# A change to a kernel

A Trainium2 kernel in raw Bass. Each change is traced through the code before it is run; then its result is given, and at the end why.

## The inputs

From the reference program:

~~~python
kernel_name = 'mk_decoder_preln_d2_seqx_r4_00b12f'
~~~

The reference program's inputs, by name, type and shape:

~~~text
x: float32 [16, 128, 512]
ctx_2048: float32 [16, 128, 512]
L0_attn_w_project: float32 [1536, 512]
L0_attn_w_out: float32 [512, 512]
L0_xattn_W_q: float32 [128, 512]
L0_xattn_W_kv: float32 [128, 1024]
L0_xattn_W_out: float32 [512, 128]
L0_xattn_b_out: float32 [128]
L0_ffn_w1: float32 [2048, 512]
L0_ffn_b1: float32 [2048]
L0_ffn_w2: float32 [512, 2048]
L0_ffn_b2: float32 [512]
L1_attn_Wqkv: float32 [512, 6144]
L1_attn_bqkv: float32 [6144]
L1_attn_Wout: float32 [2048, 512]
L1_attn_bout: float32 [512]
L1_xattn_Wq: float32 [512, 512]
L1_xattn_Wk: float32 [128, 512]
L1_xattn_Wv: float32 [128, 512]
L1_xattn_Wfc: float32 [512, 512]
L1_xattn_bfc: float32 [512]
L1_ffn_lut: float32 [16]
L1_ffn_gate_idx: int32 [1376, 512]
L1_ffn_up_idx: int32 [1376, 512]
L1_ffn_down_idx: int32 [512, 1376]
~~~

## The kernel

This version passes the check below. Parts that the changes do not touch are left out, as marked.

~~~python
from contextlib import ExitStack
import concourse.bass as bass
import concourse.mybir as mybir
import numpy as np
F32 = mybir.dt.float32
F32R = mybir.dt.float32r
BF16 = mybir.dt.bfloat16
I32 = mybir.dt.int32
ALU = mybir.AluOpType
ACT = mybir.ActivationFunctionType
AX = mybir.AxisListType
P = 128
BATCHES = 16
D = 512
KD = D // P
GB = 4
GROUPS = BATCHES // GB
# ... lines 18 to 23 stand in the diff
    def __enter__(self):
        return self
    def __exit__(self, *exc):
        self.ctx.__exit__(*exc)
# ... lines 28 to 30 left out
    def sb(self, name, shape, dt=F32):
        return self.ctx.enter_context(self.nc.sbuf_tensor(f"{self.name}_{name}", shape, dt))
    def bank(self, name, dt=F32):
        return self.ctx.enter_context(self.nc.psum_tensor(f"{self.name}_{name}", [P, 2048 // mybir.dt.size(dt)], dt))
    def sem(self, name):
        self.sems.append(self.nc.alloc_semaphore(f"{self.name}_{name}"))
        return self.sems[-1]
# ... lines 38 to 41 left out
def over_groups(eng, body):
    with eng.Fori(0, GROUPS - 1) as g:
        body(g, False)
    body(GROUPS - 1, True)
def make_identity(pool, ident, made, n=P):
# ... lines 47 to 50 left out
def layernorm(dve, nc, x, xn, tmp, n, chain, count, var_ready, rstd_ready, tiles=GB):
    ln_statistics(dve, x, tmp, chain, count, var_ready, tiles)
    return ln_apply(dve, x, xn, tmp, n, rstd_ready, tiles)
def ln_statistics(dve, x, tmp, chain, count, var_ready, tiles=GB):
    stats, moments, veps, rstd = tmp
    for j in range(tiles):
        last = dve.bn_stats(stats[:, j, :], x[:, j, :])
    last.then_inc(chain, 1)
    dve.wait_ge(chain, count + 1)
    dve.memset(veps[:, :], 0.0)
    for j in range(tiles):
        last = dve.bn_aggr(moments[:, j, :], stats[:, j, :])
    last.then_inc(chain, 1)
    dve.wait_ge(chain, count + 2)
    dve.tensor_scalar(veps[:, :], moments[:, :, 1], LN_EPS, None, ALU.add).then_inc(var_ready, 1)
def ln_apply(dve, x, xn, tmp, n, rstd_ready, tiles=GB):
    moments, rstd = tmp[1], tmp[3]
    dve.wait_ge(rstd_ready, n + 1)
    for j in range(tiles):
        last = dve.tensor_scalar(xn[:, j, :], x[:, j, :], moments[:, j, 0:1], rstd[:, j:j + 1],
                                 ALU.subtract, ALU.mult)
    return last
def ln_temps(st, tiles=GB, name="ln"):
# ... lines 74 to 78 left out
def short_attention(nc, name, x_in, x_out, wq_t, wk_t, wv_t, w_out_t, scale, causal, src_t=None, bias=None):
    E = 1 if src_t is None else 2
# ... lines 81 to 87 left out
    RING = 4
    uses = [("Q", m) for m in range(C)] + [("K", m) for m in range(KU)] + [("V", j) for j in range(GB)]
    y_after = {min((j + 1) * C * E + 2, U): [] for j in range(GB)}
    for j in range(GB):
        y_after[min((j + 1) * C * E + 2, U)].append(j)
# ... lines 93 to 95 left out
    uses += [("T", k) for k in range(KD)]
    at = {key: i for i, key in enumerate(uses)}
    WORK = len(uses)
    assert WORK % 2 == 0 and KD % 2 == 0
    x_g, out_g = grouped(x_in), grouped(x_out)
    with Stage(nc, name) as st:
# ... lines 102 to 117 left out
        src = xnT if E == 1 else st.sb("src", [P, KD, GT])
# ... lines 119 to 132 left out
        w_in, x_in_s, src_in, xres_in, stored = (st.sem(s) for s in ("w_in", "x_in", "src_in", "xres_in", "stored"))
        consts, made, hm_made = st.sem("consts"), st.sem("made"), st.sem("hm_made")
        chain, var_ready, rstd_ready, xn_ready = (st.sem(s) for s in ("chain", "var_ready", "rstd_ready", "xn_ready"))
        work_done = st.sem("work_done")
        work_free = [st.sem(f"work_free{i}") for i in range(2)]
        kbd_ready, scores_done, negmax_ready, exps_ready, rsum_ready, probs_ready, av_done = (
            st.sem(s) for s in ("kbd_ready", "scores_done", "negmax_ready", "exps_ready", "rsum_ready",
                                "probs_ready", "av_done"))
        o_by_act, o_by_dve, biased = (st.sem(s) for s in ("o_by_act", "o_by_dve", "biased"))
# ... lines 142 to 154 left out
        def _(sp):
            sp.sem_inc(stored, 16)
            sp.dma_start(x[:, :, :], x_g[0]).then_inc(x_in_s, 16)
            for w, dram in ((wq, wq_t), (wk, wk_t), (wv, wv_t), (wo, w_out_t)):
                sp.dma_start(w[:, :, :], dram.rearrange("(k p) n -> p k n", p=P)).then_inc(w_in, 16)
            if E == 2:
                sp.dma_start(src[:, :, :], src_t[0]).then_inc(src_in, 16)
            if bias is not None:
                sp.dma_start(bias_bc[:, :], bias.unsqueeze(0).broadcast_to([P, D])).then_inc(w_in, 16)
            def group(g, last):
                sp.dma_start(xres[:, :, :], x_g[g]).then_inc(xres_in, 16)
                if not last:
                    sp.wait_ge(xn_ready, g + 1)
                    sp.dma_start(x[:, :, :], x_g[g + 1]).then_inc(x_in_s, 16)
                    if E == 2:
                        filled(sp, g, ("V", GB - 1))
                        sp.dma_start(src[:, :, :], src_t[g + 1]).then_inc(src_in, 16)
                copied(sp, g, ("Y", GB - 1))
                sp.dma_start(out_g[g], y[:, :, :]).then_inc(stored, 16)
            over_groups(sp, group)
            sp.wait_ge(stored, 16 * GROUPS + 16)
        @block.gpsimd
        def _(pool):
            R = 32 // E
            pool.memset(minus_half[:, :], -0.5).then_inc(consts, 1)
            make_identity(pool, ident, made)
            pool.wait_ge(made, 2)
            pool.tensor_copy(identb[:, :], ident[:, :]).then_inc(consts, 1)
# ... lines 183 to 186 left out
            pool.affine_select(out=cmask[:, :, :], in_=cmask[:, :, :], compare_op=ALU.is_ge, fill=MASKED,
                               base=0, pattern=[[0, HB], [-1, P]], channel_multiplier=1).then_inc(consts, 1)
            pool.affine_select(out=hmask[:, :, :], in_=hmask[:, :, :], compare_op=ALU.is_ge, fill=0.0,
                               base=0, pattern=[[-R, E], [-32, HB]], channel_multiplier=1).then_inc(made, 1)
            for e in range(E):
                if E == 2:
                    pool.memset(vmask[:, e, :].rearrange("p (h f d) -> p h f d", f=E, d=R)[:, :, 1 - e, :],
                                0.0).then_inc(consts, 1)
# ... lines 195 to 199 left out
            def group(g, last):
                if bias is not None:
                    pool.wait_ge(w_in, 16 * 5)
                    pool.wait_ge(xres_in, (g + 1) * 16)
# ... lines 204 to 208 left out
                for u in range(U):
                    j, c, e = unit(u)
                    pool.wait_ge(scores_done, g * U + (u + 1))
                    pool.tensor_tensor(kbd[:, u % RING, :, :],
                                       kT[:, c if E == 1 else 0, j * P:(j + 1) * P].unsqueeze(1).broadcast_to([P, HB, P]),
                                       hmask[:, e, :].unsqueeze(2).broadcast_to([P, HB, P]),
                                       ALU.mult).then_inc(kbd_ready, 1)
# ... lines 216 to 219 left out
        def _(dve):
            dve.wait_ge(x_in_s, 16)
            dve.wait_ge(consts, 3 if E == 1 else 5)
            layernorm(dve, nc, x, xn, tmp, 0, chain, 0, var_ready, rstd_ready).then_inc(xn_ready, 1)
            def group(g, last):
# ... lines 225 to 231 left out
                for j in range(GB):
# ... lines 233 to 236 left out
                    else:
                        dve.tensor_tensor(v[:, j, :, :], bank[:, 0:VW].unsqueeze(1).broadcast_to([P, E, VW]),
                                          vmask[:, :, :], ALU.mult).then_inc(free, 1)
# ... lines 240 to 265 left out
                def residual(j):
                    bank, free = bank_of(("Y", j))
                    filled(dve, g, ("Y", j))
                    if j == 0:
                        dve.wait_ge(biased if bias is not None else xres_in, (g + 1) * (1 if bias is not None else 16))
                        dve.wait_ge(stored, g * 16 + 16)
                    dve.tensor_tensor(y[:, j, :], bank[:, :], xres[:, j, :], ALU.add).then_inc(free, 1)
                row_max(0)
                row_max(1)
                for s in range(U + 3):
# ... lines 276 to 285 left out
                    if s == U // 2 and not last:
                        dve.wait_ge(x_in_s, (g + 2) * 16)
# ... lines 288 to 290 left out
        def _(act):
            act.sem_inc(exps_ready, RING)
# ... lines 293 to 334 left out
        def _(pe):
            pe.sem_inc(scores_done, RING)
            pe.sem_inc(av_done, 2)
            pe.sem_inc(o_by_act, 2)
            pe.sem_inc(o_by_dve, 2)
            pe.sem_inc(work_free[0], 1)
            pe.sem_inc(work_free[1], 1)
# ... lines 342 to 362 left out
            pe.wait_ge(w_in, 16 * (4 if bias is None else 5))
            pe.wait_ge(consts, 3)
# ... lines 365 to 428 left out
def model_axis_attention(nc, x_in, ctx, wq, wkv, w_out, b_out, x_out):
    HEADS, DH = 8, 64
    T = D // P
    PAIRS = HEADS * DH // P
    U = HEADS * T
    LOOK, RING = 3, 4
# ... lines 435 to 437 left out
        made = [("V", s)] if s < T else []
# ... lines 439 to 449 left out
    with Stage(nc, "ma") as st:
# ... lines 451 to 475 left out
        w_in, x_in_s, ctx_in, xres_in, stored = (st.sem(s) for s in ("w_in", "x_in", "ctx_in", "xres_in", "stored"))
        consts, made = st.sem("consts"), st.sem("made")
# ... lines 478 to 499 left out
        def parts_of(use):
            kind, n = use[2]
# ... lines 502 to 551 left out
        def _(pool):
# ... lines 553 to 560 left out
            def batch(b, last):
                for u in range(U):
                    pool.wait_ge(rsum_ready, b * U + (u + 1))
                    r = u % RING
                    pool.tensor_tensor(probs[:, r, :], probs[:, r, :], rsum[:, r:r + 1].broadcast_to([P, D]),
                                       ALU.mult).then_inc(probs_ready, 1)
# ... lines 567 to 570 left out
        def _(dve):
            dve.wait_ge(x_in_s, 16)
# ... lines 573 to 588 left out
            def batch(b, last):
                for s in range(U):
# ... lines 591 to 597 left out
                    if s == LN_STEP and not last:
                        dve.wait_ge(x_in_s, (b + 2) * 16)
# ... lines 600 to 602 left out
                dve.wait_ge(xres_in, (b + 1) * 16)
                dve.wait_ge(stored, b * 16 + 16)
                dve.wait_ge(y_done, b + 1)
                dve.scalar_tensor_tensor(y[:, :], y_bank[:, :], bo[:, :], xres[:, :], ALU.add, ALU.add).then_inc(y_ready, 1)
            dve.wait_ge(w_in, 16 * 5)
            over_batches(dve, batch)
        @block.scalar
        def _(act):
            act.sem_inc(exps_ready, RING)
# ... lines 612 to 616 left out
            def head_out(b, h):
                act.wait_ge(av_done, b * HEADS + (h + 1 + 2))
# ... lines 619 to 635 left out
        def _(pe):
            pe.sem_inc(av_done, 2)
            pe.sem_inc(o_copied, 1)
            pe.sem_inc(y_ready, 1)
            pe.sem_inc(work_free[0], 1)
            pe.sem_inc(work_free[1], 1)
            pe.wait_ge(made, 2)
            pe.wait_ge(w_in, 16 * 5)
            pe.wait_ge(consts, 5)
# ... lines 645 to 648 left out
            def project(use):
                bank, (kind, n) = take(use), use[2]
                cols = slice(n * P, (n + 1) * P)
# ... lines 652 to 672 left out
            def attend(b, last, h):
                for t in (T - 2, T - 1):
                    copied(pe, (b, last, ("PT", h * T + t)))
                pe.wait_ge(o_copied, b * HEADS + (h + 1))
# ... lines 677 to 681 left out
            def output(b, h):
                pe.wait_ge(o_copied, b * HEADS + (h + 2))
# ... lines 684 to 715 left out
class Chain:
    def __init__(self, eng, sem):
        self.eng, self.sem, self.base, self.n = eng, sem, 0, 0
    def start(self, base):
        self.base, self.n = base, 0
    def link(self, ins):
        ins.then_inc(self.sem, 1)
        self.n += 1
        self.eng.wait_ge(self.sem, self.base + self.n)
def bit_mlp(nc, x_in, w1_t, b1, w2_t, b2, x_out):
    F = 4 * D
# ... lines 727 to 730 left out
    with Stage(nc, "bm") as st:
# ... lines 732 to 766 left out
        w1_in, w2_in, b_in, x_in_s, xres_in, stored = (st.sem(s) for s in ("w1_in", "w2_in", "b_in", "x_in", "xres_in", "stored"))
        consts, made = st.sem("consts"), st.sem("made")
        w1_sum, w2_sum, w_total, w_ready = (st.sem(s) for s in ("w1_sum", "w2_sum", "w_total", "w_ready"))
        chain_s, var_ready, rstd_ready, x_used = (st.sem(s) for s in ("chain", "var_ready", "rstd_ready", "x_used"))
        q1_ready, t1_done, t1_copied, h_done, h_ready, gelu_done = (
            st.sem(s) for s in ("q1_ready", "t1_done", "t1_copied", "h_done", "h_ready", "gelu_done"))
        shift_ready, u_ready, scale2_ready, t_ready, q2_ready, t2_done, t2_copied, y_done, y_ready, biased = (
            st.sem(s) for s in ("shift_ready", "u_ready", "scale2_ready", "t_ready", "q2_ready", "t2_done",
                                "t2_copied", "y_done", "y_ready", "biased"))
        t2_copied_a = st.sem("t2_copied_a")
# ... lines 777 to 782 left out
        def _(sp):
            sp.sem_inc(stored, 16)
            sp.dma_start(w1f[:, :, :], w1_t.rearrange("(k p) n -> p k n", p=P)).then_inc(w1_in, 16)
            sp.dma_start(x[:, :], x_in[0]).then_inc(x_in_s, 16)
            sp.dma_start(w2f[:, :, :], w2_t.rearrange("(k p) n -> p k n", p=P)).then_inc(w2_in, 16)
            sp.dma_start(b1_bc[:, :], b1.unsqueeze(0).broadcast_to([P, F])).then_inc(b_in, 16)
            sp.dma_start(b2_bc[:, :], b2.unsqueeze(0).broadcast_to([P, D])).then_inc(b_in, 16)
            def batch(b, last):
                sp.dma_start(xres[:, :], x_in[b]).then_inc(xres_in, 16)
                if not last:
                    sp.wait_ge(x_used, b + 1)
                    sp.dma_start(x[:, :], x_in[b + 1]).then_inc(x_in_s, 16)
                sp.wait_ge(y_ready, b + 2)
                sp.dma_start(x_out[b], y[:, :]).then_inc(stored, 16)
            over_batches(sp, batch)
            sp.wait_ge(stored, 16 * BATCHES + 16)
        @block.gpsimd
        def _(pool):
            pool.memset(minus_half[:, :], -0.5).then_inc(consts, 1)
            pool.memset(ones[:, :], 1.0).then_inc(consts, 1)
            pool.memset(round_c[:, :], ROUND).then_inc(consts, 1)
            make_identity(pool, ident, made)
            pool.wait_ge(made, 2)
            pool.tensor_copy(identb[:, :], ident[:, :]).then_inc(consts, 1)
            pool.wait_ge(consts, 4)
# ... lines 808 to 813 left out
            def batch(b, last):
                pool.wait_ge(xres_in, (b + 1) * 16)
                pool.tensor_tensor(xres[:, :], xres[:, :], b2_bc[:, :], ALU.add).then_inc(biased, 1)
# ... lines 817 to 822 left out
        def _(dve):
            ch = Chain(dve, chain_s)
            dve.wait_ge(w2_in, 16)
            dve.tensor_reduce(absum[:, 1:2], w2f[:, :, :], AX.XY, ALU.add, apply_absolute_value=True).then_inc(w2_sum, 1)
# ... lines 827 to 830 left out
            for i, (w, q) in enumerate(((w1f, w1q), (w2f, w2q))):
                ch.link(dve.tensor_scalar(w[:, :, :], w[:, :, :], winv[:, i:i + 1], ROUND, ALU.mult, ALU.add))
                ch.link(dve.tensor_scalar(w[:, :, :], w[:, :, :], ROUND + 1, ROUND - 1, ALU.min, ALU.max))
                dve.tensor_scalar(q[:, :, :], w[:, :, :], -ROUND, None, ALU.add).then_inc(w_ready, 1)
            prelude = ch.n
            def norm_moments(src_stats, moments, veps, n):
                dve.memset(veps[:, :], 0.0)
                ch.link(dve.bn_aggr(moments, src_stats))
                dve.tensor_scalar(veps[:, :], moments[:, 1:2], LN_EPS, None, ALU.add).then_inc(var_ready, 1)
                dve.wait_ge(rstd_ready, n)
            def scales(s, i):
                ch.link(dve.tensor_scalar(s[:, 0:1], s[:, 0:1], 1e-5, None, ALU.max))
                ch.link(dve.reciprocal(s[:, 1:2], s[:, 0:1]))
                ch.link(dve.tensor_scalar(s[:, 2:3], s[:, 1:2], 127.0, None, ALU.mult))
                return dve.tensor_scalar(s[:, 3:4], s[:, 0:1], wout[:, i:i + 1], None, ALU.mult)
            def front_a(n, base, norms):
                ch.start(base)
                dve.wait_ge(x_in_s, (n + 1) * 16)
                ch.link(dve.bn_stats(f_stats[:, 0, :], x[:, :]))
                norm_moments(f_stats[:, 0, :], f_mom[:, 0, :], f_veps, norms + 1)
                ins = dve.tensor_scalar(xn[:, :], x[:, :], f_mom[:, 0, 0:1], f_rstd[:, 0:1], ALU.subtract, ALU.mult)
                ins.then_inc(x_used, 1)
                dve.wait_ge(x_used, n + 1)
                ch.link(dve.bn_stats(f_stats[:, 0, :], xn[:, :]))
                norm_moments(f_stats[:, 0, :], f_mom[:, 0, :], f_veps, norms + 2)
                ch.link(dve.tensor_scalar(xn[:, :], xn[:, :], f_mom[:, 0, 0:1], f_rstd[:, 0:1], ALU.subtract, ALU.mult))
                ch.link(dve.tensor_reduce(scal1[:, 0:1], xn[:, :], AX.X, ALU.max, apply_absolute_value=True))
                ch.link(scales(scal1, 0))
                ch.link(dve.tensor_scalar(xn[:, :], xn[:, :], scal1[:, 2:3], ROUND, ALU.mult, ALU.add))
                ch.link(dve.tensor_scalar(xn[:, :], xn[:, :], ROUND + 127, ROUND - 128, ALU.min, ALU.max))
                dve.tensor_scalar(q1[:, :], xn[:, :], -ROUND, None, ALU.add).then_inc(q1_ready, 1)
                assert ch.n == LINKS_F, ch.n
            def front_b(n):
                for i in range(HB):
                    dve.wait_ge(h_done, n * HB + (i + 1))
                    cols = slice(i * D, (i + 1) * D)
                    dve.scalar_tensor_tensor(h[:, cols], h_bank[i][:, :], scal1[:, 3:4], b1_bc[:, cols],
                                             ALU.mult, ALU.add).then_inc(h_ready, 1)
            def back_a1(b, base):
# ... lines 870 to 873 left out
                ch.link(ins)
                norm_moments(g_stats[:, :, :], g_mom[:, :], g_veps, 3 * b + 3)
                ch.link(dve.tensor_tensor(shift[:, :], g_mom[:, 0:1], g_rstd[:, :], ALU.mult))
                dve.tensor_scalar(shift[:, :], shift[:, :], -1.0, None, ALU.mult).then_inc(shift_ready, 1)
            def back_a2(b):
                dve.wait_ge(u_ready, b + 1)
                ch.link(dve.tensor_reduce(scal2[:, 0:1], u[:, :], AX.X, ALU.max, apply_absolute_value=True))
                scales(scal2, 1).then_inc(scale2_ready, 1)
            def back_b(b):
                dve.wait_ge(t_ready, b + 1)
                ch.link(dve.tensor_scalar(u[:, :], u[:, :], ROUND + 127, ROUND - 128, ALU.min, ALU.max))
                dve.tensor_scalar(q2[:, :], u[:, :], -ROUND, None, ALU.add).then_inc(q2_ready, 1)
# ... lines 886 to 888 left out
            def batch(b, last):
# ... lines 890 to 899 left out
                assert done + ch.n == LINKS_B, (done, ch.n)
# ... lines 901 to 904 left out
                dve.wait_ge(stored, b * 16 + 16)
                dve.scalar_tensor_tensor(y[:, :], y_bank[:, :], scal2[:, 3:4], xres[:, :],
                                         ALU.mult, ALU.add).then_inc(y_ready, 1)
            over_batches(dve, batch)
        @block.scalar
        def _(act):
# ... lines 911 to 915 left out
            def gelu(n):
                for i in range(HB):
                    act.wait_ge(h_ready, n * HB + (i + 1))
                    cols = slice(i * D, (i + 1) * D)
                    act.activation(h[:, cols], h[:, cols], ACT.Gelu).then_inc(gelu_done, 1)
# ... lines 921 to 934 left out
            act.wait_ge(consts, 4)
            over_batches(act, batch)
        @block.tensor
        def _(pe):
            for credited in (q2_ready, t2_copied, t2_copied_a, y_ready):
                pe.sem_inc(credited, 1)
            pe.wait_ge(consts, 4)
# ... lines 942 to 961 left out
            def batch(b, last):
# ... lines 963 to 973 left out
                pe.wait_ge(t2_copied_a, b + 2)
                pe.wait_ge(y_ready, b + 1)
                for k in range(KF):
# ... lines 977 to 984 stand in the diff
        w = [st.sb(f"w{i}", [P, KD, 3 * DH]) for i in range(2)]
        bias = [st.sb(f"bias{i}", [P, 3]) for i in range(2)]
        wo = st.sb("wo", [P, HEADS, D])
# ... lines 988 to 1002 left out
        sums = st.sb("sums", [P, GB])
        rsum = st.sb("rsum", [P, GB])
        probs = st.sb("probs", [P, GB, P])
# ... lines 1006 to 1011 stand in the diff
        wo_in, x_in_s, xres_in, stored = (st.sem(s) for s in ("wo_in", "x_in", "xres_in", "stored"))
        consts, made = st.sem("consts"), st.sem("made")
        chain, var_ready, rstd_ready, xn_ready, xt_done, xt_copied = (
            st.sem(s) for s in ("chain", "var_ready", "rstd_ready", "xn_ready", "xt_done", "xt_copied"))
        q_done, k_done, v_done, vt_done, s_done, pt_done, o_done, y_done = (
            st.sem(s) for s in ("q_done", "k_done", "v_done", "vt_done", "s_done", "pt_done", "o_done", "y_done"))
        q_copied, k_copied, v_copied, vt_copied, pt_copied, o_copied, y_copied = (
# ... lines 1019 to 1033 stand in the diff
            def load_weights(h, parity):
                sp.dma_start(w[parity][:, :, :], w_heads[h]).then_inc(w_in[parity], 16)
                sp.dma_start(bias[parity][:, :], b_heads[h]).then_inc(w_in[parity], 16)
# ... lines 1037 to 1042 stand in the diff
                sp.dma_start(xres[:, :, :], x_g[g]).then_inc(xres_in, 16)
                if not last:
                    sp.wait_ge(xn_ready, g + 1)
                    sp.dma_start(x[:, :, :], x_g[g + 1]).then_inc(x_in_s, 16)
# ... lines 1047 to 1066 stand in the diff
            pool.tensor_copy(identb[:, :], ident[:, :]).then_inc(consts, 1)
            pool.memset(cmask[:, :, :], 0.0).then_inc(made, 1)
            pool.wait_ge(made, 3)
            pool.affine_select(out=cmask[:, :, :], in_=cmask[:, :, :], compare_op=ALU.is_ge, fill=MASKED,
# ... lines 1071 to 1081 stand in the diff
        @block.vector
# ... lines 1083 to 1090 stand in the diff
                                          AX.X, ALU.max, negate=True).then_inc(negmax_ready, 1)
                        dve.wait_ge(exps_ready, n)
                        dve.reciprocal(rsum[:, :], sums[:, :]).then_inc(rsum_ready, 1)
                        dve.wait_ge(rsum_ready, n)
                        for j in range(GB):
                            ins = dve.tensor_scalar(probs[:, j, :], probs[:, j, :], rsum[:, j:j + 1], None, ALU.mult)
                        ins.then_inc(probs_ready, 1)
                    if made:
                        dve.wait_ge(q_done, n + 1)
                        dve.tensor_scalar(qT[:, :], q_bank[:, :], bias[parity][:, 0:1], SCALE, ALU.add,
                                          ALU.mult).then_inc(q_copied, 1)
# ... lines 1102 to 1107 stand in the diff
                steps(dve, g, step)
                for j in range(GB):
                    dve.wait_ge(y_done, g * GB + (j + 1))
                    if j == 0:
                        dve.wait_ge(biased, g + 1)
                        dve.wait_ge(stored, g * 16 + 16)
                    dve.tensor_tensor(y[:, j, :], y_bank[:, :], xres[:, j, :], ALU.add).then_inc(y_copied, 1)
                    if j == 0 and not last:
                        dve.wait_ge(x_in_s, (g + 2) * 16)
# ... lines 1117 to 1119 left out
        def _(act):
            def xnT_out(g):
                for k in range(KD):
                    act.wait_ge(xt_done, g * KD + (k + 1))
# ... lines 1124 to 1130 stand in the diff
                            ins = act.activation(probs[:, j, :], s_bank[:, j * P:(j + 1) * P], ACT.Exp,
                                                 bias=negmax[:, j:j + 1], accum_out=sums[:, j:j + 1])
                        ins.then_inc(exps_ready, 1)
                    if made:
                        act.wait_ge(k_done, n + 1)
                        act.activation(kT[:, :], k_bank[:, :], ACT.Identity, bias=bias[parity][:, 1:2]).then_inc(k_copied, 1)
                    if attended:
                        act.wait_ge(o_done, n)
                        act.copy(oT[:, h - 1, :], o_bank[:, :]).then_inc(o_copied, 1)
                    if made:
                        act.wait_ge(v_done, n + 1)
                        act.activation(vT[:, :], v_bank[:, :], ACT.Identity, bias=bias[parity][:, 2:3]).then_inc(v_copied, 1)
                steps(act, g, step)
# ... lines 1144 to 1147 left out
        def _(pe):
            pe.sem_inc(y_copied, 1)
            pe.sem_inc(o_copied, 1)
# ... lines 1151 to 1160 left out
            pe.wait_ge(consts, 3)
            def group(g, last):
                pe.wait_ge(xt_copied, g * KD + KD)
                def project(bank, parity, part, done):
                    for k in range(KD):
# ... lines 1166 to 1172 stand in the diff
                        pe.matmul(s_bank[:, :], identb[:, :], cmask[:, :, :].rearrange("p j k -> p (j k)"), start=True, stop=False)
                        for j in range(GB):
                            cols = slice(j * P, (j + 1) * P)
                            ins = pe.matmul(s_bank[:, cols], qT[:, cols], kT[:, cols], start=False, stop=j == GB - 1)
                        ins.then_inc(s_done, 1)
                    if made:
                        pe.wait_ge(w_in[parity], (n - parity) * 16 + 32)
                        project(q_bank, parity, 0, q_done)
                    if attended:
                        pe.wait_ge(probs_ready, n)
                        for j in range(GB):
                            ins = pe.transpose(pt_bank[:, j * P:(j + 1) * P], probs[:, j, :], ident[:, :])
                        ins.then_inc(pt_done, 1)
                    if made:
                        project(k_bank, parity, 1, k_done)
                    if attended:
                        pe.wait_ge(vt_copied, n)
                        pe.wait_ge(pt_copied, n)
                        pe.wait_ge(o_copied, n)
                        for j in range(GB):
                            ins = pe.matmul(o_bank[:, j * P:(j + 1) * P], v[:, j, :], probsT[:, j, :], start=True, stop=True)
                        ins.then_inc(o_done, 1)
                    if made:
                        project(v_bank, parity, 2, v_done)
                        pe.wait_ge(v_copied, n + 1)
                        for j in range(GB):
                            ins = pe.transpose(vt_bank[:, j * P:(j + 1) * P], vT[:, j * P:(j + 1) * P], ident[:, :])
                        ins.then_inc(vt_done, 1)
                steps(pe, g, step)
                pe.wait_ge(o_copied, g * HEADS + (HEADS + 1))
                pe.wait_ge(wo_in, 32)
                for j in range(GB):
                    pe.wait_ge(y_copied, g * GB + (j + 1))
                    for k in range(HEADS):
                        ins = pe.matmul(y_bank[:, :], oT[:, k, j * P:(j + 1) * P], wo[:, k, :], start=k == 0, stop=k == HEADS - 1)
                    ins.then_inc(y_done, 1)
# ... lines 1209 to 1228 stand in the diff
        x = st.sb("x", [P, GB, D])
        xn = st.sb("xn", [P, GB, D])
        xres = st.sb("xres", [P, GB, D])
        xnT = st.sb("xnT", [P, KD, GT])
        act_gate = st.sb("act_gate", [P, 2, GT])
        hT = st.sb("hT", [P, M, GT])
        y = st.sb("y", [P, GB, D])
        g_bank = [st.bank(f"g{i}") for i in range(2)]
# ... lines 1237 to 1268 stand in the diff
                    sp.wait_ge(xn_ready, g + 1)
                    sp.dma_start(x[:, :, :], x_g[g + 1]).then_inc(x_in_s, 16)
                sp.wait_ge(y_copied, g * GB + (GB + 2))
                sp.dma_start(out_g[g], y[:, :, :]).then_inc(stored, 16)
            over_groups(sp, group)
            sp.wait_ge(stored, 16 * GROUPS + 16)
        @block.gpsimd
        def _(pool):
            pool.memset(minus_half[:, :], -0.5).then_inc(consts, 1)
            make_identity(pool, ident, made)
            pool.wait_ge(consts, 1)
            rstd_step(pool, tmp, minus_half, 0, var_ready, rstd_ready)
            def group(g, last):
                if not last:
                    rstd_step(pool, tmp, minus_half, g + 1, var_ready, rstd_ready)
# ... lines 1284 to 1302 stand in the diff
                for m in range(M):
                    rows = P if m < M - 1 else TAIL
                    dve.wait_ge(silu_done, g * M + (m + 1))
                    dve.wait_ge(up_done, g * M + (m + 1))
                    dve.tensor_tensor(hT[0:rows, m, :], u_bank[m % 2][0:rows, :], act_gate[0:rows, m % 2, :],
                                      ALU.mult).then_inc(h_ready, 1)
                for j in range(GB):
                    dve.wait_ge(y_done, g * GB + (j + 1))
                    if j == 0:
                        dve.wait_ge(xres_in, (g + 1) * 16)
                        dve.wait_ge(stored, g * 16 + 16)
                    dve.tensor_tensor(y[:, j, :], y_bank[j % 2][:, :], xres[:, j, :], ALU.add).then_inc(y_copied, 1)
                    if j == 0 and not last:
                        dve.wait_ge(x_in_s, (g + 2) * 16)
# ... lines 1317 to 1319 left out
        def _(act):
# ... lines 1321 to 1325 left out
            def group(g, last):
                for m in range(M):
                    rows = P if m < M - 1 else TAIL
                    act.wait_ge(gate_done, g * M + (m + 1))
                    act.wait_ge(h_ready, g * M + (m if m else 1))
                    act.activation(act_gate[0:rows, m % 2, :], g_bank[m % 2][0:rows, :], ACT.Silu).then_inc(silu_done, 1)
# ... lines 1332 to 1335 left out
        def _(pe):
            pe.sem_inc(y_copied, 2)
            pe.sem_inc(h_ready, 1)
            pe.wait_ge(made, 2)
            def transposed_xn(g):
                pe.wait_ge(xn_ready, g + 1)
                for k in range(KD):
                    pe.wait_ge(xt_copied, g * KD + k)
                    for j in range(GB):
# ... lines 1345 to 1351 stand in the diff
                    rows = P if m < M - 1 else TAIL
                    pe.wait_ge(h_ready, g * M + (m if m else 1))
                    for bank, w, done in ((g_bank, wg, gate_done), (u_bank, wu, up_done)):
                        for k in range(KD):
                            ins = pe.matmul(bank[m % 2][0:rows, :], w[:, k, m * P:m * P + rows], xnT[:, k, :],
# ... lines 1357 to 1362 stand in the diff
                        rows = P if m < M - 1 else TAIL
                        ins = pe.matmul(y_bank[j % 2][:, :], hT[0:rows, m, j * P:(j + 1) * P], wd[0:rows, m, :],
                                        start=m == 0, stop=m == M - 1)
                    ins.then_inc(y_done, 1)
                if not last:
                    transposed_xn(g + 1)
            over_groups(pe, group)
def layout(inputs):
    a = {n: np.asarray(v) for n, v in inputs.items()}
# ... lines 1372 to 1377 stand in the diff
        "ma_wq": c(a["L0_xattn_W_q"]), "ma_wkv": c(a["L0_xattn_W_kv"]), "ma_w_out": c(a["L0_xattn_W_out"]), "ma_b_out": c(a["L0_xattn_b_out"]),
        "bm_w1_t": c(a["L0_ffn_w1"].T), "bm_b1": c(a["L0_ffn_b1"]), "bm_w2_t": c(a["L0_ffn_w2"].T), "bm_b2": c(a["L0_ffn_b2"]),
# ... lines 1380 to 1386 stand in the diff
STAGES = [
    lambda nc, a, x, y: short_attention(nc, "sa", x, y, a["sa_w_proj_t"][:, 0:D], a["sa_w_proj_t"][:, D:2 * D],
# ... lines 1389 to 1400 stand in the diff
        after = out if last else nc.dram_tensor(f"stream{n}", [BATCHES, P, D], F32, kind="Internal").ap()
        stage(nc, a, stream, after)
        stream = after
def kernel(**inputs):
# ... lines 1405 to 1409 left out
    aps = {n[3:]: nc.dram_tensor(n, a.shape, _mybir.dt.from_np(a.dtype), kind="ExternalInput").ap() for n, a in arrays.items()}
    out = nc.dram_tensor("out_0_dram", (BATCHES, P, D), F32, kind="ExternalOutput").ap()
    build(nc, aps, out)
    return _run(nc, [arrays], core_ids=[0]).results[0]["out_0_dram"]
~~~

## The check

Each version is built for the chip and then run in the instruction-level simulator with its race detector on. The run must end, and the outputs must be finite and agree with the reference within bounds. A version can fail by a data race, a semaphore race, a deadlock, NaN or inf, wrong values, a read of memory that it has not written, or a refusal by the build. The simulator fills memory that was never written with NaN and refuses most reads of bytes that still belong to an earlier tile.

## Change 1, to the kernel above

~~~diff
--- before.py
+++ after.py
@@ -18,6 +18,14 @@
 GT = GB * P
 LN_EPS = 1e-5
 MASKED = -1e30
+HIDDEN = 1376
+HIDDEN_TILES = -(-HIDDEN // P)
+ENTRIES = 16
+GATE_AT, UP_AT, DOWN_AT = 0, KD * HIDDEN, 2 * KD * HIDDEN
+ROW = DOWN_AT + HIDDEN_TILES * D
+SLICES = 32
+SLICE = ROW // SLICES
+assert SLICE * SLICES == ROW
 class Stage:
     def __init__(self, nc, name):
         self.nc, self.name, self.ctx, self.sems = nc, name, ExitStack(), []
@@ -977,8 +985,11 @@
                     ins = pe.matmul(y_bank[:, :], q2T[:, k, :], w2q[:, k, :], start=k == 0, stop=k == KF - 1)
                 ins.then_inc(y_done, 1)
             over_batches(pe, batch)
-def self_attention_128(nc, x_in, w_heads, b_heads, w_out, b_out, x_out):
+def self_attention_128(nc, x_in, w_heads, b_heads, w_out, b_out, x_out, lut, indices, looked_up):
     HEADS, DH = 16, P
+    HALF = ENTRIES // 2
+    SUMS = 7
+    assert SLICES == GROUPS * HEADS // 2
     SCALE = DH ** -0.5
     x_g, out_g = grouped(x_in), grouped(x_out)
     with Stage(nc, "sb") as st:
@@ -1006,6 +1017,11 @@
         probsT = st.sb("probsT", [P, GB, P])
         oT = st.sb("oT", [P, HEADS, GT])
         y = st.sb("y", [P, GB, D])
+        table = st.sb("table", [P, ENTRIES])
+        idx = st.sb("idx", [P, SLICE], I32)
+        terms = st.sb("terms", [P, HALF, SLICE])
+        first_half = st.sb("first_half", [P, SLICE])
+        found = st.sb("found", [P, SLICE])
         q_bank, k_bank, v_bank, vt_bank, s_bank, pt_bank, o_bank, y_bank = (
             st.bank(n) for n in ("bq", "bk", "bv", "bvt", "bs", "bpt", "bo", "by"))
         w_in = [st.sem(f"w_in{i}") for i in range(2)]
@@ -1019,15 +1035,17 @@
             st.sem(s) for s in ("q_copied", "k_copied", "v_copied", "vt_copied", "pt_copied", "o_copied", "y_copied"))
         negmax_ready, exps_ready, rsum_ready, probs_ready, biased = (
             st.sem(s) for s in ("negmax_ready", "exps_ready", "rsum_ready", "probs_ready", "biased"))
+        table_in, idx_in, terms_made, sums_made, found_stored = (
+            st.sem(s) for s in ("table_in", "idx_in", "terms_made", "sums_made", "found_stored"))
         block = st.block()
         def steps(eng, g, step):
-            n0 = g * HEADS
-            step(n0, 0, 0, True, False)
+            n0, s0 = g * HEADS, g * (HEADS // 2)
+            step(n0, 0, 0, True, False, None)
             with eng.Fori(0, HEADS // 2 - 1) as i:
-                step(n0 + 2 * i + 1, 2 * i + 1, 1, True, True)
-                step(n0 + 2 * i + 2, 2 * i + 2, 0, True, True)
-            step(n0 + HEADS - 1, HEADS - 1, 1, True, True)
-            step(n0 + HEADS, HEADS, 0, False, True)
+                step(n0 + 2 * i + 1, 2 * i + 1, 1, True, True, (s0 + i, 0))
+                step(n0 + 2 * i + 2, 2 * i + 2, 0, True, True, (s0 + i, 1))
+            step(n0 + HEADS - 1, HEADS - 1, 1, True, True, (s0 + (HEADS // 2 - 1), 0))
+            step(n0 + HEADS, HEADS, 0, False, True, (s0 + (HEADS // 2 - 1), 1))
         @block.sync
         def _(sp):
             sp.sem_inc(stored, 16)
@@ -1037,6 +1055,8 @@
             sp.dma_start(x[:, :, :], x_g[0]).then_inc(x_in_s, 16)
             load_weights(0, 0)
             load_weights(1, 1)
+            sp.dma_start(table[:, :], lut.unsqueeze(0).broadcast_to([P, ENTRIES])).then_inc(table_in, 16)
+            sp.dma_start(idx[:, :], indices[0]).then_inc(idx_in, 16)
             sp.dma_start(wo[:, :, :], w_out.rearrange("(k p) n -> p k n", p=P)).then_inc(wo_in, 16)
             sp.dma_start(bias_bc[:, :], b_out.unsqueeze(0).broadcast_to([P, D])).then_inc(wo_in, 16)
             def group(g, last):
@@ -1047,20 +1067,31 @@
                 def used(h):
                     sp.wait_ge(v_copied, g * HEADS + h + 1)
                     sp.wait_ge(q_copied, g * HEADS + h + 1)
+                def lookup(n, final):
+                    if not final:
+                        sp.wait_ge(terms_made, 2 * n + 2)
+                        sp.dma_start(idx[:, :], indices[n + 1]).then_inc(idx_in, 16)
+                    sp.wait_ge(sums_made, SUMS * n + (SUMS + 1))
+                    sp.dma_start(looked_up[n], found[:, :]).then_inc(found_stored, 16)
                 with sp.Fori(0, HEADS // 2 - 1) as i:
                     for p in range(2):
                         used(2 * i + p)
                         load_weights(2 * i + (p + 2), p)
+                    lookup(g * (HEADS // 2) + i, False)
                 if not last:
                     for p in range(2):
                         used(HEADS - 2 + p)
                         load_weights(p, p)
+                lookup(g * (HEADS // 2) + (HEADS // 2 - 1), last)
                 sp.wait_ge(y_copied, g * GB + (GB + 1))
                 sp.dma_start(out_g[g], y[:, :, :]).then_inc(stored, 16)
             over_groups(sp, group)
             sp.wait_ge(stored, 16 * GROUPS + 16)
+            sp.wait_ge(found_stored, 16 * SLICES + 16)
         @block.gpsimd
         def _(pool):
+            pool.sem_inc(sums_made, 1)
+            pool.sem_inc(found_stored, 16)
             pool.memset(minus_half[:, :], -0.5).then_inc(consts, 1)
             make_identity(pool, ident, made)
             pool.wait_ge(made, 2)
@@ -1071,11 +1102,29 @@
                                base=0, pattern=[[0, GB], [-1, P]], channel_multiplier=1).then_inc(consts, 1)
             rstd_step(pool, tmp, minus_half, 0, var_ready, rstd_ready)
             pool.wait_ge(wo_in, 32)
+            def add(n, count, out, left, right):
+                if count % 3:
+                    pool.wait_ge(sums_made, SUMS * n + (count + 1))
+                pool.tensor_tensor(out, left, right, ALU.add).then_inc(sums_made, 1)
+            def halve(n, count, out):
+                add(n, count, terms[:, 0:4, :], terms[:, 0:4, :], terms[:, 4:8, :])
+                add(n, count + 1, terms[:, 0:2, :], terms[:, 0:2, :], terms[:, 2:4, :])
+                add(n, count + 2, out, terms[:, 0, :], terms[:, 1, :])
+            def lookup(n):
+                pool.wait_ge(terms_made, 2 * n + 1)
+                halve(n, 0, first_half[:, :])
+                pool.wait_ge(terms_made, 2 * n + 2)
+                halve(n, 3, terms[:, 0, :])
+                pool.wait_ge(found_stored, n * 16 + 16)
+                pool.wait_ge(sums_made, SUMS * n + SUMS)
+                pool.tensor_tensor(found[:, :], first_half[:, :], terms[:, 0, :], ALU.add).then_inc(sums_made, 1)
             def group(g, last):
                 pool.wait_ge(xres_in, (g + 1) * 16)
                 for j in range(GB):
                     ins = pool.tensor_tensor(xres[:, j, :], xres[:, j, :], bias_bc[:, :], ALU.add)
                 ins.then_inc(biased, 1)
+                with pool.Fori(0, HEADS // 2) as i:
+                    lookup(g * (HEADS // 2) + i)
                 if not last:
                     rstd_step(pool, tmp, minus_half, g + 1, var_ready, rstd_ready)
             over_groups(pool, group)
@@ -1083,8 +1132,18 @@
         def _(dve):
             dve.wait_ge(x_in_s, 16)
             layernorm(dve, nc, x, xn, tmp, 0, chain, 0, var_ready, rstd_ready).then_inc(xn_ready, 1)
+            dve.wait_ge(table_in, 16)
+            def make_terms(n, half):
+                if half == 0:
+                    dve.wait_ge(idx_in, n * 16 + 16)
+                dve.wait_ge(sums_made, SUMS * n + (1 if half == 0 else 1 + SUMS // 2))
+                for j in range(HALF):
+                    entry = half * HALF + j
+                    ins = dve.tensor_scalar(terms[:, j, :], idx[:, :], float(entry), table[:, entry:entry + 1],
+                                            ALU.is_equal, ALU.mult)
+                ins.then_inc(terms_made, 1)
             def group(g, last):
-                def step(n, h, parity, made, attended):
+                def step(n, h, parity, made, attended, part):
                     if attended:
                         dve.wait_ge(s_done, n)
                         dve.tensor_reduce(negmax[:, :], s_bank[:, :].rearrange("p (j k) -> p j k", j=GB),
@@ -1102,6 +1161,7 @@
                     if attended:
                         dve.wait_ge(pt_done, n)
                         dve.tensor_copy(probsT[:, :, :].rearrange("p j q -> p (j q)"), pt_bank[:, :]).then_inc(pt_copied, 1)
+                        make_terms(*part)
                     if made:
                         dve.wait_ge(vt_done, n + 1)
                         dve.tensor_copy(v[:, :, :].rearrange("p j d -> p (j d)"), vt_bank[:, :]).then_inc(vt_copied, 1)
@@ -1124,7 +1184,7 @@
                     act.copy(xnT[:, k, :], y_bank[:, :]).then_inc(xt_copied, 1)
             xnT_out(0)
             def group(g, last):
-                def step(n, h, parity, made, attended):
+                def step(n, h, parity, made, attended, part):
                     if attended:
                         act.wait_ge(negmax_ready, n)
                         for j in range(GB):
@@ -1166,7 +1226,7 @@
                         ins = pe.matmul(bank[:, :], w[parity][:, k, part * DH:(part + 1) * DH], xnT[:, k, :],
                                         start=k == 0, stop=k == KD - 1)
                     ins.then_inc(done, 1)
-                def step(n, h, parity, made, attended):
+                def step(n, h, parity, made, attended, part):
                     if attended:
                         pe.wait_ge(q_copied, n)
                         pe.wait_ge(k_copied, n)
@@ -1209,20 +1269,15 @@
                 if not last:
                     transposed_xn(g + 1)
             over_groups(pe, group)
-def table_mlp(nc, x_in, lut, gate_t, up_t, down_t, x_out):
-    F = 1376
-    M = -(-F // P)
+def table_mlp(nc, x_in, looked_up, x_out):
+    F, M = HIDDEN, HIDDEN_TILES
     TAIL = F - (M - 1) * P
-    ENTRIES = 16
-    RING = 3
     x_g, out_g = grouped(x_in), grouped(x_out)
     with Stage(nc, "tm") as st:
-        table = st.sb("table", [P, ENTRIES])
-        idx = [st.sb(f"idx{i}", [P, 4 * D], I32) for i in range(RING)]
-        term = st.sb("term", [P, 4 * D])
-        wg = st.sb("wg", [P, KD, F])
-        wu = st.sb("wu", [P, KD, F])
-        wd = st.sb("wd", [P, M, D])
+        row = st.sb("row", [P, ROW])
+        wg = row[:, GATE_AT:UP_AT].rearrange("p (k n) -> p k n", k=KD)
+        wu = row[:, UP_AT:DOWN_AT].rearrange("p (k n) -> p k n", k=KD)
+        wd = row[:, DOWN_AT:ROW].rearrange("p (m n) -> p m n", m=M)
         ident = st.sb("ident", [P, P])
         minus_half = st.sb("minus_half", [P, GB])
         tmp = ln_temps(st)
@@ -1237,32 +1292,21 @@
         u_bank = [st.bank(f"u{i}") for i in range(2)]
         y_bank = [st.bank(f"y{i}") for i in range(2)]
         xt_bank = st.bank("xt")
-        table_in, x_in_s, xres_in, stored = (st.sem(s) for s in ("table_in", "x_in", "xres_in", "stored"))
-        idx_in = [st.sem(f"idx_in{i}") for i in range(RING)]
-        consts, made, term_done, looked_up = (st.sem(s) for s in ("consts", "made", "term_done", "looked_up"))
+        w_in, x_in_s, xres_in, stored = (st.sem(s) for s in ("w_in", "x_in", "xres_in", "stored"))
+        consts, made = st.sem("consts"), st.sem("made")
         chain, var_ready, rstd_ready, xn_ready, xt_done, xt_copied = (
             st.sem(s) for s in ("chain", "var_ready", "rstd_ready", "xn_ready", "xt_done", "xt_copied"))
         gate_done, up_done, silu_done, h_ready, y_done, y_copied = (
             st.sem(s) for s in ("gate_done", "up_done", "silu_done", "h_ready", "y_done", "y_copied"))
+        WEIGHT_LOADS = [(0, 11), (11, DOWN_AT // SLICE + 1), (DOWN_AT // SLICE + 1, 27), (27, SLICES)]
         block = st.block()
-        gate_v, up_v = (t.rearrange("(k p) n -> p k n", p=P) for t in (gate_t, up_t))
-        down_v = down_t[0:(M - 1) * P, :].rearrange("(k p) n -> p k n", p=P)
-        chunks = [(P, F, v[:, k, :], w[:, k, :]) for v, w in ((gate_v, wg), (up_v, wu)) for k in range(KD)]
-        for k0, k1 in ((0, 3), (3, 6), (6, M - 1)):
-            chunks.append((P, (k1 - k0) * D, down_v[:, k0:k1, :], wd[:, k0:k1, :]))
-        chunks.append((TAIL, D, down_t[(M - 1) * P:F, :], wd[0:TAIL, M - 1, :]))
-        def like(ap, w):
-            return ap if len(w.shape) == 2 else ap.rearrange("p (k n) -> p k n", n=D)
         @block.sync
         def _(sp):
             sp.sem_inc(stored, 16)
-            sp.dma_start(table[:, :], lut.unsqueeze(0).broadcast_to([P, ENTRIES])).then_inc(table_in, 16)
-            for c, (rows, cols, src, w) in enumerate(chunks):
-                if c >= RING:
-                    sp.wait_ge(looked_up, c - RING + 1)
-                sp.dma_start(like(idx[c % RING][0:rows, 0:cols], w), src).then_inc(idx_in[c % RING], 16)
-                if c == 0:
-                    sp.dma_start(x[:, :, :], x_g[0]).then_inc(x_in_s, 16)
+            sp.dma_start(x[:, :, :], x_g[0]).then_inc(x_in_s, 16)
+            for s0, s1 in WEIGHT_LOADS:
+                sp.dma_start(row[:, s0 * SLICE:s1 * SLICE].rearrange("p (s n) -> p s n", n=SLICE),
+                             looked_up[s0:s1].rearrange("s p n -> p s n")).then_inc(w_in, 16)
             def group(g, last):
                 sp.dma_start(xres[:, :, :], x_g[g]).then_inc(xres_in, 16)
                 if not last:
@@ -1284,19 +1328,6 @@
             over_groups(pool, group)
         @block.vector
         def _(dve):
-            terms = Chain(dve, term_done)
-            dve.wait_ge(table_in, 16)
-            for c, (rows, cols, src, w) in enumerate(chunks):
-                dve.wait_ge(idx_in[c % RING], 16 * (c // RING + 1))
-                i_ap, t_ap = (like(b[0:rows, 0:cols], w) for b in (idx[c % RING], term))
-                for j in range(ENTRIES):
-                    ins = dve.tensor_scalar(w if j == 0 else t_ap, i_ap, float(j), table[0:rows, j:j + 1], ALU.is_equal, ALU.mult)
-                    terms.link(ins)
-                    if j:
-                        ins = dve.tensor_tensor(w, w, t_ap, ALU.add)
-                        if j < ENTRIES - 1:
-                            terms.link(ins)
-                ins.then_inc(looked_up, 1)
             dve.wait_ge(x_in_s, 16)
             layernorm(dve, nc, x, xn, tmp, 0, chain, 0, var_ready, rstd_ready).then_inc(xn_ready, 1)
             def group(g, last):
@@ -1345,7 +1376,7 @@
                         ins = pe.transpose(xt_bank[:, j * P:(j + 1) * P], xn[:, j, k * P:(k + 1) * P], ident[:, :])
                     ins.then_inc(xt_done, 1)
             transposed_xn(0)
-            pe.wait_ge(looked_up, len(chunks))
+            pe.wait_ge(w_in, 16 * 2)
             def group(g, last):
                 pe.wait_ge(xt_copied, g * KD + KD)
                 for m in range(M):
@@ -1357,6 +1388,7 @@
                                             start=k == 0, stop=k == KD - 1)
                         ins.then_inc(done, 1)
                 pe.wait_ge(h_ready, g * M + (M + 1))
+                pe.wait_ge(w_in, 16 * len(WEIGHT_LOADS))
                 for j in range(GB):
                     pe.wait_ge(y_copied, g * GB + (j + 1))
                     for m in range(M):
@@ -1372,6 +1404,9 @@
     c = np.ascontiguousarray
     ctx_t = c(a["ctx_2048"].reshape(GROUPS, GT, KD, P).transpose(0, 3, 2, 1))
     heads = lambda w: c(w.reshape(w.shape[0], 8, 4, 16).transpose(0, 2, 1, 3).reshape(w.shape[0], D))
+    gate, up, down = (a[f"L1_ffn_{n}_idx"].T for n in ("gate", "up", "down"))
+    down = np.pad(down, ((0, HIDDEN_TILES * P - HIDDEN), (0, 0)))
+    indices = np.concatenate([w.reshape(-1, P, w.shape[1]).transpose(1, 0, 2).reshape(P, -1) for w in (gate, up, down)], axis=1)
     return {
         "x": c(a["x"]), "ctx": c(a["ctx_2048"]), "ctx_t": ctx_t,
         "sa_w_proj_t": c(a["L0_attn_w_project"].T), "sa_w_out_t": c(a["L0_attn_w_out"].T),
@@ -1380,7 +1415,7 @@
         "sb_w_heads": c(a["L1_attn_Wqkv"].reshape(KD, P, 3, 16, P).transpose(3, 1, 0, 2, 4).reshape(16, P, KD, 3 * P)),
         "sb_b_heads": c(a["L1_attn_bqkv"].reshape(3, 16, P).transpose(1, 2, 0)),
         "sb_w_out": c(a["L1_attn_Wout"]), "sb_b_out": c(a["L1_attn_bout"]),
-        "tm_lut": c(a["L1_ffn_lut"]), "tm_gate_t": c(a["L1_ffn_gate_idx"].T), "tm_up_t": c(a["L1_ffn_up_idx"].T), "tm_down_t": c(a["L1_ffn_down_idx"].T),
+        "tm_lut": c(a["L1_ffn_lut"]), "tm_indices": c(indices.reshape(P, SLICES, SLICE).transpose(1, 0, 2)),
         "gq_wq_t": heads(c(a["L1_xattn_Wq"].T)), "gq_wk_t": c(a["L1_xattn_Wk"].T), "gq_wv_t": c(a["L1_xattn_Wv"].T),
         "gq_w_out_t": c(heads(a["L1_xattn_Wfc"]).T), "gq_b_out": c(a["L1_xattn_bfc"]),
     }
@@ -1389,12 +1424,14 @@
                                         a["sa_w_proj_t"][:, 2 * D:3 * D], a["sa_w_out_t"], 32 ** -0.5, True),
     lambda nc, a, x, y: model_axis_attention(nc, x, a["ctx"], a["ma_wq"], a["ma_wkv"], a["ma_w_out"], a["ma_b_out"], y),
     lambda nc, a, x, y: bit_mlp(nc, x, a["bm_w1_t"], a["bm_b1"], a["bm_w2_t"], a["bm_b2"], y),
-    lambda nc, a, x, y: self_attention_128(nc, x, a["sb_w_heads"], a["sb_b_heads"], a["sb_w_out"], a["sb_b_out"], y),
+    lambda nc, a, x, y: self_attention_128(nc, x, a["sb_w_heads"], a["sb_b_heads"], a["sb_w_out"], a["sb_b_out"], y,
+                                           a["tm_lut"], a["tm_indices"], a["looked_up"]),
     lambda nc, a, x, y: short_attention(nc, "gq", x, y, a["gq_wq_t"], a["gq_wk_t"], a["gq_wv_t"], a["gq_w_out_t"],
                                         16 ** -0.5, False, a["ctx_t"], a["gq_b_out"]),
-    lambda nc, a, x, y: table_mlp(nc, x, a["tm_lut"], a["tm_gate_t"], a["tm_up_t"], a["tm_down_t"], y),
+    lambda nc, a, x, y: table_mlp(nc, x, a["looked_up"], y),
 ]
 def build(nc, a, out):
+    a = dict(a, looked_up=nc.dram_tensor("looked_up", [SLICES, P, SLICE], F32, kind="Internal").ap())
     stream = a["x"]
     for n, stage in enumerate(STAGES):
         last = n == len(STAGES) - 1
~~~

### Trace

1. The diff in order.
- Constants: `HIDDEN`, `ENTRIES`, `ROW`, `SLICES`, `SLICE`.
- `self_attention_128`: new arguments; `HALF` = 8, `SUMS` = 7; buffers `table`, `idx`, `terms`, `first_half`, `found`; semaphores `table_in`, `idx_in`, `terms_made`, `sums_made`, `found_stored`; `steps` passes a sixth argument.
- sync: table and first index load, `lookup` per pair of heads, a final wait.
- gpsimd: two credits, a tree of adds, a `Fori` of 8 lookups.
- vector: `make_terms` after the `pt_copied` copy. scalar and tensor: signature only.
- `table_mlp`: one `row` buffer with three views, four loads on one semaphore `w_in`, lookup removed, PE waits at 32 and at 64.
- `layout`, `STAGES`, `build`: packed indices and an internal DRAM tensor `looked_up`.

2. Sizes. `ROW` = 2·4·1376 + 11·512 = 11008 + 5632 = 16640, and 16640 / 32 = 520, so the assertion holds. `SLICES == GROUPS * HEADS // 2` is 4·16/2 = 32. The attention stage gains 64 + 2080 + 16640 + 2080 + 2080 = 22944 bytes per partition. Its big tensors (w 12288, wo 32768, oT 32768, about seven of 8192 or fewer) leave it near 160 KB of about 208 KiB. In `table_mlp` `row` takes 66560 bytes, the same as the old three weights, and the rings disappear.

3. Layout. Gate transposed is 512 × 1376, reshaped (4, 128, 1376) and moved to (128, 4·1376); this is `(k n)` of `wg`. Down is padded to 1408 rows, giving 11 tiles of 512, which is `(m n)` of `wd`. The padded rows of tile 10 are written with `lut[0]` but PE reads only `wd[0:rows]` with 96 rows. Slice s of `looked_up` is columns 520s to 520s+519, and the load puts it at the same columns. The values agree.

4. Could the terms be overwritten while Pool adds? `make_terms(n, 0)` waits `sums_made` ≥ 7n+1; n = 0 needs the credit only, n = 1 needs 8 = credit + 7 adds. Half 1 waits 7n+4, credit plus three adds, the third being the last reader of half 0. For n = 31 these are 218 and 221. Every overwrite follows its readers.

5. Pool's own chain. Counts 1, 2, 4, 5 wait 7n+2, 7n+3, 7n+5, 7n+6, each equal to the adds already issued plus the credit. Count 0 relies on `terms_made` 2n+1, which DVE raises after seeing 7n+1. Count 3 relies on `terms_made` 2n+2, raised after 7n+4. The closing add waits 7n+7 and `found_stored` 16n+16. All `sums_made` increments come from this chained sequence, so no threshold is ambiguous. The in-place adds read and write the same element, and their other inputs are disjoint planes; operands are all SBUF, so GpSimd may use them.

6. `idx` and `found`. SP reloads `idx` after `terms_made` 2n+2, when both halves have read slice n; DVE waits `idx_in` 16n+16 with one load in flight. `found` is stored after `sums_made` 7n+8 and overwritten only after `found_stored` 16(n+1)+16, credit included. At most one store is outstanding. The last call passes `final` True with n = 31, so `indices[32]` is never touched; the last dynamic trip has n = 30 and reads slice 31.

7. Deadlock on SP? Iteration i loads weights 2i+2 and 2i+3 before `lookup(8g+i)`. That lookup waits for half 1, made in step 2i+2, whose weights are already issued. Step 2i+3 needs slice n+1, issued before the `sums_made` wait. For step 15 of group 0, slice 7 was issued in iteration 6; step 16 makes half 1 of slice 7, then `lookup(7)` loads slice 8 for the next group. Pool finishes eight lookups before `rstd_step(g+1)`; DVE reaches that layernorm only after all steps. There is no cycle.

8. Across stages, `sp.wait_ge(found_stored, 16 * SLICES + 16)` holds the stage until all 32 stores have landed, so `looked_up` is complete before `table_mlp`. `table_in` is waited at 16 before the first term.

9. `table_mlp` loads. `DOWN_AT // SLICE` is 21, since 21·520 = 10920 < 11008, so `WEIGHT_LOADS` is (0,11), (11,22), (22,27), (27,32). The first two cover columns 0 to 11439, all gate and up weights. The coverage is right.

10. Are the waits on `w_in` right? SP issues all four loads back to back, with no wait between, each `.then_inc(w_in, 16)`. PE does `pe.wait_ge(w_in, 16 * 2)` and then reads `wg` and `wu`. The increments come as +1 per SDMA engine. The Trainium skill's DMA page states that two DMAs in flight sharing one semaphore can fill the count, and that completion is not FIFO per issuing engine. So 32 can be met, for example, by 12 of load 0, 10 of load 1, 6 of load 2 and 4 of load 3, with part of `row` not landed. Which increments satisfy 32 is undetermined.

11. Does something else order loads 0 and 1 before those reads? PE earlier waited `made`, `xn_ready` and `xt_copied`; none descends from `w_in`. The second wait, 64, is the full sum and is sound, but comes after the gate and up matmuls. The removed `looked_up` wait counted DVE completions, with a separate `idx_in[c % RING]` per slot, so it had no such ambiguity. Other weight waits printed here use full totals (16·4 or 16·5, `wo_in` 32), unlike this one. The question stays open in the code and becomes the finding.

12. Remaining places. The PE views `wg[:, k, ...]` keep partitions in dim 0 and contiguous columns. `x` in `table_mlp` is still loaded under `x_in_s`, alone. The `part` argument reaches all three `step` definitions.

13. Weighing. The lookup pipeline inside the attention stage closes on its counts. The one fault is the partial wait of 32 with up to 64 increments in flight on `w_in`. It would appear as a semaphore race in the detector; the unordered read of `row` is its consequence. The doubt is whether the detector treats loads from one queue as ordered. The forecast is a semaphore race.

Verdict before the run: it fails with a semaphore race (chance of passing: 21 in 100).

### Result

The version failed with a semaphore race.

~~~text
SemaphoreRace: PE (I-10553) waits for semaphore $100 tm_w_in >= 32, which can be met by SP (I-10159) (incremented it to 16), SP (I-10160) (incremented it to 32) and also by SP (I-10161) (incremented it to 48), SP (I-10162) (incremented it to 64): on hardware the wait may pass after either.
~~~

## Trying a fix

Steps 10 and 11 found this fault. PE's `tm_w_in` >= 32 is `pe.wait_ge(w_in, 16 * 2)`; SP's I-10159 to I-10162 are the four weight loads, totalling 64. The first two loads need a count that the last two cannot raise.

~~~diff
--- before.py
+++ after.py
@@ -1293,5 +1293,6 @@
         y_bank = [st.bank(f"y{i}") for i in range(2)]
         xt_bank = st.bank("xt")
-        w_in, x_in_s, xres_in, stored = (st.sem(s) for s in ("w_in", "x_in", "xres_in", "stored"))
+        w_in = [st.sem(f"w_in{i}") for i in range(2)]
+        x_in_s, xres_in, stored = (st.sem(s) for s in ("x_in", "xres_in", "stored"))
         consts, made = st.sem("consts"), st.sem("made")
         chain, var_ready, rstd_ready, xn_ready, xt_done, xt_copied = (
@@ -1305,7 +1306,7 @@
             sp.sem_inc(stored, 16)
             sp.dma_start(x[:, :, :], x_g[0]).then_inc(x_in_s, 16)
-            for s0, s1 in WEIGHT_LOADS:
+            for n, (s0, s1) in enumerate(WEIGHT_LOADS):
                 sp.dma_start(row[:, s0 * SLICE:s1 * SLICE].rearrange("p (s n) -> p s n", n=SLICE),
-                             looked_up[s0:s1].rearrange("s p n -> p s n")).then_inc(w_in, 16)
+                             looked_up[s0:s1].rearrange("s p n -> p s n")).then_inc(w_in[n // 2], 16)
             def group(g, last):
                 sp.dma_start(xres[:, :, :], x_g[g]).then_inc(xres_in, 16)
@@ -1377,5 +1378,5 @@
                     ins.then_inc(xt_done, 1)
             transposed_xn(0)
-            pe.wait_ge(w_in, 16 * 2)
+            pe.wait_ge(w_in[0], 16 * 2)
             def group(g, last):
                 pe.wait_ge(xt_copied, g * KD + KD)
@@ -1389,5 +1390,5 @@
                         ins.then_inc(done, 1)
                 pe.wait_ge(h_ready, g * M + (M + 1))
-                pe.wait_ge(w_in, 16 * len(WEIGHT_LOADS))
+                pe.wait_ge(w_in[1], 16 * 2)
                 for j in range(GB):
                     pe.wait_ge(y_copied, g * GB + (j + 1))
~~~

`w_in[0]` gets 32 from slices 0 to 21, all of gate and up and the start of down; `w_in[1]` gets 32 from slices 22 to 31. Each wait is now a full total, and PE passes both before reading `wd`. The stage takes one more semaphore, a small risk beside the printed number 100. A second fault could show behind the first, in the values or in left-out lines, though the lookup counts close. Chance of passing: 91 in 100.

The patched version passed the check.

The run confirms that the four loads on two semaphores, with both waits at a full total of 32, meet the check; the patched version was not run on a chip. The patch cures the fault. It keeps all four loads back to back and the early start of the gate and up matmuls, adds no order, and gives up nothing but one more semaphore. No other printed wait shows the same slip.

## Why change 1 failed

The deciding rule is in the Trainium skill's DMA page: each engine adds its own +1, completion is not FIFO per issuing engine, and DMAs in flight that share a semaphore can fill each other's count. Before the change PE waited for the full `looked_up` total, raised by DVE behind its own waits.

By that page the fault is real on a chip too: PE could multiply stale bytes in place of gate or up weights (not run).

The trace in hindsight. The forecast was right, for the right cause. Step 10 decided it, and its sample 12 + 10 + 6 + 4 recounts to 32. Step 9's boundary recounts as well: 21 · 520 = 10920, below 11008, so 22 slices cover gate and up. Step 11 is false where it says that the other printed weight waits use full totals: `pe.wait_ge(w_in[parity], (n - parity) * 16 + 32)` is a running count. It is safe because SP reloads that parity only after `used(h)`, whose `v_copied` and `q_copied` follow that PE wait. The result settles the doubt in step 13 for this wait: the checker does not treat the increments that the four loads issued from one queue make on the shared `w_in` as coming in order. Step 2's total near 160 KB rested partly on left-out allocations; no run raised a space refusal. Step 8 leans on `Stage` exit code that is printed only in part. The lookup pipeline of steps 4 to 7 stands unchanged in the patched version, which passed.

To carry over. When a change replaces one wait by an early wait on part of several DMA loads, check every load outside that part that increments the same semaphore. Its increment is safe when it is ordered after the wait, or after the increments that the wait counts. Otherwise give the partial sum its own semaphore, or issue the later loads only after one of these.
